# A change to a kernel

A Trainium2 kernel in raw Bass. Each change is traced through the code before it is run; then its result is given, and at the end why.

## The inputs

From the reference program:

~~~python
kernel_name = 'mk_metaformer_d2_conv_nchw1024_r4_d5f992'
~~~

The reference program's inputs, by name, type and shape:

~~~text
x: float32 [4, 256, 24, 24]
L0_conv_global_token: float32 [1, 1, 64]
L0_conv_in_proj_w: float32 [256, 64]
L0_conv_conv_w: float32 [128, 4]
L0_conv_conv_b: float32 [128]
L0_conv_x_proj_w: float32 [36, 128]
L0_conv_dt_proj_w: float32 [128, 4]
L0_conv_dt_proj_b: float32 [128]
L0_conv_A_log: float32 [128, 16]
L0_conv_D: float32 [128]
L0_conv_out_proj_w: float32 [64, 128]
L0_ffn_gate_w: float32 [8, 256]
L0_ffn_w1: float32 [8, 1024, 256]
L0_ffn_w2: float32 [8, 256, 1024]
L1_conv_global_token: float32 [1, 1, 64]
L1_conv_in_proj_w: float32 [256, 64]
L1_conv_conv_w: float32 [128, 4]
L1_conv_conv_b: float32 [128]
L1_conv_x_proj_w: float32 [36, 128]
L1_conv_dt_proj_w: float32 [128, 4]
L1_conv_dt_proj_b: float32 [128]
L1_conv_A_log: float32 [128, 16]
L1_conv_D: float32 [128]
L1_conv_out_proj_w: float32 [64, 128]
L1_ffn_gate_w: float32 [8, 256]
L1_ffn_w13_weight: float32 [8, 1024, 256]
L1_ffn_w2_weight: float32 [8, 256, 512]
~~~

## The kernel

This version passes the check below. Parts that the changes do not touch are left out, as marked.

~~~python
from contextlib import ExitStack, contextmanager
import concourse.bass as bass
from concourse import mybir
F32 = mybir.dt.float32
BF16 = mybir.dt.bfloat16
U32 = mybir.dt.uint32
ALU = mybir.AluOpType
ACT = mybir.ActivationFunctionType
AX = mybir.AxisListType.X
P = 128
BATCH, SIDE = 4, 24
PIX = SIDE * SIDE
TOK = BATCH * PIX
ROWS = 4
PT = ROWS * SIDE
T = 4 * PT
NT = TOK // PT
TPB = PIX // PT
# ... lines 19 to 29 stand in the diff
PACKW = _at
@contextmanager
def semaphores(nc):
    made = []
    def new(name):
        made.append(nc.alloc_semaphore(name))
        return made[-1]
    yield new
    nc.clear_and_free_semaphores(made)
    nc.all_engine_barrier()
def wait(eng, sem, count):
    if isinstance(count, int) and count <= 0:
        return
    eng.wait_ge(sem, count)
def tile_pairs(eng, body):
    body(0)
# ... lines 46 to 58 stand in the diff
        @block.tensor
        def _(pe):
            for q in range(NB + 1):
                if q < NB:
                    wait(pe, sem["cent"], q - 1)
                    for i in range(2):
                        mm = nc.tensor.matmul(ps[:, q % 2, 0:W], ones[:], X[:, i, q * W:(q + 1) * W],
                                              start=(i == 0), stop=(i == 1))
# ... lines 67 to 73 stand in the diff
                                              start=(i == 0), stop=(i == 1))
# ... lines 75 to 164 stand in the diff
        hi = sb("hi", [P, T], BF16)
        mid = sb("mid", [P, T], BF16)
        r1 = sb("r1", [P, T])
# ... lines 168 to 214 stand in the diff
                wait(pe, sem["dbu"], g - 1)
                if n == 0:
# ... lines 217 to 329 stand in the diff
                nc.scalar.copy(hi[0:BC, :], zb_ps[0:BC, :]).then_inc(sem["hi"], 1)
            def b_mid(t):
# ... lines 332 to 337 stand in the diff
                    act.wait_ge(sem["w"], t + 1)
# ... lines 339 to 398 stand in the diff
                                               in1=zb_ps[0:BC, :], op0=ALU.mult, op1=ALU.add
# ... lines 400 to 406 stand in the diff
            def times_b(t, r, n):
                g = t * N + n
                dve.wait_ge(sem["b"], g + 1)
                if n == 0:
                    dve.wait_ge(sem["w"], t + 1)
                wait(dve, sem["scan"], g - NDBU + 1)
                nc.vector.tensor_tensor(dbu[:, n % NDBU, :], w[:, r, :], b_ps(n), ALU.mult).then_inc(sem["dbu"], 1)
            def scan(t, n, slot):
                g = t * N + n
                dve.wait_ge(sem["da"], g + 1)
                dve.wait_ge(sem["dbu"], g + 1)
                wait(dve, sem["hc"], g - N + 1)
                first = h[:, n, T - 1:T] if slot is None else carry[:, slot, n:n + 1] if isinstance(slot, int) \
# ... lines 420 to 509 stand in the diff
D = 256
HALVES = TS // P
class Chain:
    def __init__(self, eng, sem):
        self.eng, self.sem, self.n = eng, sem, 0
    def __call__(self, ins):
        self.n += 1
# ... lines 517 to 523 stand in the diff
            return ctx.enter_context(nc.sbuf_tensor(f"{L}_{name}", shape, dt))
        sem = {k: new(f"{L}_{k}") for k in
               "logit turned rows_a rows_d expo ask_e marks rank chain slots".split()}
        s_sent = [new(f"{L}_sent{k}") for k in range(2)]
        rows = sb("rows", [P, NQ, D])
# ... lines 529 to 531 left out
        one = sb("one", [P, 4, NQ])
        cnt = sb("cnt", [P, 4, E])
        steps = sb("steps", [P, 16])
# ... lines 535 to 537 left out
        block = ctx.enter_context(nc.Block())
# ... lines 539 to 544 left out
        def _(pe):
            for q in range(NQ):
                for i in range(2):
                    mm = nc.tensor.matmul(ps[:, 0, q * E:(q + 1) * E], Xn[:, i, q * P:(q + 1) * P],
                                          gate[:, i * E:(i + 1) * E], start=(i == 0), stop=(i == 1))
            mm.then_inc(sem["logit"], 1)
            for q in range(NQ):
                b = 1 + q % 4
                wait(pe, sem["rows_d"] if q % 2 else sem["rows_a"], (q - 4) // 2 + 1 if q >= 4 else 0)
                for i in range(2):
                    mm = nc.tensor.transpose(ps[:, b, i * P:(i + 1) * P], Xn[:, i, q * P:(q + 1) * P], m["ident"][:])
# ... lines 556 to 558 left out
            nc.tensor.matmul(ps[:, 5, 0:NQ * E], m["ones"][:], mp[:].rearrange(flat), start=False, stop=True)
            nc.tensor.matmul(ps[:, 6, 0:E], m["ones"][:], cnt[:, 3, :], start=True, stop=True).then_inc(sem["rank"], 1)
        @block.scalar
        def _(act):
            for q in range(0, NQ, 2):
                act.wait_ge(sem["turned"], q + 1)
                nc.scalar.copy(rows[:, q, :], ps[:, 1 + q % 4, 0:D]).then_inc(sem["rows_a"], 1)
            act.wait_ge(sem["ask_e"], 1)
            if grouped:
                nc.scalar.activation(sc[:], sc[:], ACT.Exp).then_inc(sem["expo"], 1)
            else:
                nc.scalar.activation(one[:, 1, :], one[:, 0, :], ACT.Exp).then_inc(sem["expo"], 1)
# ... lines 571 to 635 left out
            link(nc.vector.tensor_tensor_scan(cnt[:, 2, :], m["ones"][:, 0:E], cnt[:, 1, :], 0.0, ALU.mult, ALU.add))
# ... lines 637 to 663 left out
def experts(nc, m, L, w1, w2, F, gated):
    ps, ident = m["ps"], m["ident"]
    FB = F // P
    HB = FB // 2 if gated else FB
    with ExitStack() as ctx:
        new = ctx.enter_context(semaphores(nc))
        def sb(name, shape, dt=F32):
            return ctx.enter_context(nc.sbuf_tensor(f"{L}_{name}", shape, dt))
# ... lines 672 to 674 left out
        sem = {k: new(f"{L}_{k}") for k in
               "turned xt hid act up out yev".split()}
# ... lines 677 to 685 left out
        block = ctx.enter_context(nc.Block())
# ... lines 687 to 801 left out
def combine(nc, m, L):
    X, ps = m["X"], m["ps"]
    NB = 4
    with ExitStack() as ctx:
        new = ctx.enter_context(semaphores(nc))
        got = ctx.enter_context(nc.sbuf_tensor(f"{L}_got", [P, NB, 2, D], F32))
        mix = ctx.enter_context(nc.sbuf_tensor(f"{L}_mix", [P, NB, 2, D], F32))
        s_got = [new(f"{L}_got{k}") for k in range(NB)]
        sem = {k: new(f"{L}_{k}") for k in "scaled mixed turned added".split()}
        block = ctx.enter_context(nc.Block())
        @block.gpsimd
        def _(pool):
            for q in range(NQ):
                wait(pool, sem["mixed"], q - NB + 1)
                for s in range(2):
                    nc.gpsimd.indirect_dma_start(
                        out=got[:, q % NB, s, :], out_offset=None, in_=m["ys"],
                        in_offset=bass.IndirectOffsetOnAxis(ap=m["slots"][:, s, q:q + 1], axis=0)
                        ).then_inc(s_got[q % NB], 16)
        @block.scalar
        def _(act):
            for q in range(NQ):
                act.wait_ge(s_got[q % NB], 32 * (q // NB + 1))
                wait(act, sem["mixed"], q - NB + 1)
                nc.scalar.activation(mix[:, q % NB, 0, :], got[:, q % NB, 0, :], ACT.Copy,
                                     scale=m["p01"][:, 0, q:q + 1]).then_inc(sem["scaled"], 1)
        @block.vector
        def _(dve):
            for q in range(NQ + 1):
                if q < NQ:
                    dve.wait_ge(sem["scaled"], q + 1)
                    wait(dve, sem["turned"], q - NB + 1)
                    nc.vector.scalar_tensor_tensor(out=mix[:, q % NB, 1, :], in0=got[:, q % NB, 1, :],
                                                   scalar=m["p01"][:, 1, q:q + 1], in1=mix[:, q % NB, 0, :],
                                                   op0=ALU.mult, op1=ALU.add).then_inc(sem["mixed"], 1)
# ... lines 837 to 843 left out
        def _(pe):
            for q in range(NQ):
                pe.wait_ge(sem["mixed"], q + 1)
                wait(pe, sem["added"], q - 3)
                for i in range(2):
                    mm = nc.tensor.transpose(ps[:, q % 4, i * P:(i + 1) * P], mix[:, q % NB, 1, i * P:(i + 1) * P],
                                             m["ident"][:])
                mm.then_inc(sem["turned"], 1)
def program(nc, inputs, out):
    with ExitStack() as ctx:
        def sb(name, shape, dt=F32):
            return ctx.enter_context(nc.sbuf_tensor(name, shape, dt))
# ... lines 856 to 862 stand in the diff
            "sel": sb("sel", [BC, 2 * N, P], BF16),
            "mask": sb("mask", [P, 2]),
            "tri": sb("tri", [P, P]),
            "iota": sb("iota", [P, 64]),
            "slots": sb("slots", [P, 2, NQ], U32),
# ... lines 868 to 873 stand in the diff
        zero = sb("zero", [P, 2048])
        gates = sb("gates", [P, 2, 2 * E])
        s_load = [ctx.enter_context(nc.semaphore(f"load{k}")) for k in range(10)]
        s_zero = ctx.enter_context(nc.semaphore("zeroed"))
        s_one = ctx.enter_context(nc.semaphore("one"))
        s_out = ctx.enter_context(nc.semaphore("stored"))
        with nc.sbuf_tensor("sel_f", [BC, 2 * N, P], F32) as sel_f, nc.Block() as block:
            @block.sync
            def _(eng):
# ... lines 883 to 886 left out
                for s, (dst, src) in zip(s_load, loads):
                    eng.dma_start(dst, src).then_inc(s, 16)
                eng.wait_ge(s_one, 3)
                rows = 2048 // D * P
# ... lines 891 to 896 left out
                eng.wait_ge(s_zero, 16 * -(-KT * TS // rows))
            @block.vector
            def _(eng):
                nc.vector.memset(zero[:], 0.0).then_inc(s_one, 1)
                nc.vector.memset(m["ones"][:], 1.0).then_inc(s_one, 1)
                nc.vector.memset(m["ones_c"][:], 1.0 / 256).then_inc(s_one, 1)
# ... lines 903 to 909 stand in the diff
            layer_norm(nc, m, f"L{layer}t", 1e-5)
            route(nc, m, f"L{layer}r", gates[:, layer, :], layer == 1)
            experts(nc, m, f"L{layer}e", inputs[f"up{layer}"], inputs[f"down{layer}"], 1024, layer == 1)
            combine(nc, m, f"L{layer}s")
            if STAGES <= 2 * layer + 2:
                break
        with nc.Block() as block:
            @block.sync
            def _(eng):
                eng.dma_start(out, m["X"][:]).then_inc(s_out, 16)
# ... lines 920 to 939 stand in the diff
    put("A", g("A_log"))
    return a
def host_arrays(np, inputs):
# ... lines 943 to 949 stand in the diff
        sel[r, r % 32, :] = 1
    arrays["sel"] = sel
    mask = np.zeros((P, 2), np.float32)
    mask[32:, 0] = -1
    mask[64:, 1] = -1
    arrays["mask"] = mask
    arrays["tri"] = np.triu(np.ones((P, P), np.float32), 1)
    arrays["iota"] = np.tile(np.arange(64, dtype=np.float32), (P, 1))
# ... lines 958 to 968 left out
def kernel(**inputs):
# ... lines 970 to 973 left out
    arrays = host_arrays(np, inputs)
# ... lines 975 to 981 left out
~~~

## The check

Each version is built for the chip and then run in the instruction-level simulator with its race detector on. The run must end, and the outputs must be finite and agree with the reference within bounds. A version can fail by a data race, a semaphore race, a deadlock, NaN or inf, wrong values, a read of memory that it has not written, or a refusal by the build. The simulator fills memory that was never written with NaN and refuses most reads of bytes that still belong to an earlier tile.

## Change 1, to the kernel above

~~~diff
--- before.py
+++ after.py
@@ -19,11 +19,15 @@
 N = 16
 TAPS = 4
 E = 8
-NDBU, NCREP, NHC = 4, 4, 8
+NDBU, NHC = 4, 8
+CN = 4
+PAD = 2
+IMG = PAD + 2 * PIX
+EXP_LN, SILU = "natural_log_exp_and_others", "silu_and_others"
 BC = 96
 PACK = {}
 _at = 0
-for _name, _w in (("in", 512), ("bc", BC), ("out", 256), ("conv_w", 4), ("conv_b", 1), ("dt_b", 1), ("D", 1),
+for _name, _w in (("in_u", 5 * P), ("taps", 5 * P), ("in_z", 2 * P), ("bc", BC), ("out", 2 * P), ("conv_b", 1), ("dt_b", 1), ("D", 1),
                   ("A", N), ("tok", 1), ("xdt", 128), ("dtw", 128)):
     PACK[_name] = (_at, _at + _w)
     _at += _w
@@ -46,13 +50,24 @@
     with eng.Fori(1, NT // 2 - 1) as p:
         body(p)
     body(NT // 2 - 1)
-def layer_norm(nc, m, L, eps):
-    X, Xn, ps, ones = m["X"], m["Xn"], m["ps"], m["ones_c"]
-    W, NB = 384, TOK // 384
+def layer_norm(nc, m, L, eps, tok=None):
+    X, ps, ones = m["X"], m["ps"], m["ones_c"]
+    NB = 2 * BATCH
+    W = TOK // NB
+    seq = tok is not None
+    def block_of(q):
+        if seq:
+            a = (q // 2) * IMG + PAD + (q % 2) * 2 * W
+            return m["Xn"][:, a:a + 2 * W].rearrange("p (h i w) -> p i h w", i=2, w=SIDE)
+        return m["Xn"][:, 0:2 * TOK].rearrange("p (i t) -> p i t", i=2)[:, :, q * W:(q + 1) * W].rearrange(
+            "p i (h w) -> p i h w", w=SIDE)
+    def rows(v):
+        return v.rearrange("p (h w) -> p h w", w=SIDE)
+    def both(v):
+        return rows(v).unsqueeze(1).to_broadcast([P, 2, W // SIDE, SIDE])
     with ExitStack() as ctx:
         new = ctx.enter_context(semaphores(nc))
-        sem = {k: new(f"{L}_{k}") for k in
-               ("mean", "cent", "sq", "var", "ln", "rstd", "norm")}
+        sem = {k: new(f"{L}_{k}") for k in ("mean", "cent", "sq", "var", "ln", "rstd", "norm")}
         sq = ctx.enter_context(nc.sbuf_tensor(f"{L}_sq", [P, 2, 2, W], F32))
         rs = ctx.enter_context(nc.sbuf_tensor(f"{L}_rs", [P, 2, 2, W], F32))
         block = ctx.enter_context(nc.Block())
@@ -67,7 +82,7 @@
                     mm.then_inc(sem["mean"], 1)
                 if q > 0:
                     b = q - 1
-                    pe.wait_ge(sem["sq"], b + 1)
+                    pe.wait_ge(sem["sq"], 2 * b + 2)
                     wait(pe, sem["ln"], b - 1)
                     for i in range(2):
                         mm = nc.tensor.matmul(ps[:, 2 + b % 2, 0:W], ones[:], sq[:, b % 2, i, :],
@@ -75,90 +90,98 @@
                     mm.then_inc(sem["var"], 1)
         @block.vector
         def _(dve):
+            if seq:
+                for b in range(BATCH):
+                    nc.vector.memset(m["Xn"][:, b * IMG:b * IMG + 1], 0.0)
+                    nc.vector.tensor_copy(m["Xn"][:, b * IMG + 1:b * IMG + PAD], tok)
             for q in range(NB + 1):
                 if q < NB:
                     dve.wait_ge(sem["mean"], q + 1)
-                    nc.vector.tensor_tensor(Xn[:, :, q * W:(q + 1) * W], X[:, :, q * W:(q + 1) * W],
-                                            ps[:, q % 2, 0:W].unsqueeze(1).to_broadcast([P, 2, W]),
-                                            ALU.subtract).then_inc(sem["cent"], 1)
+                    nc.vector.tensor_tensor(block_of(q), X[:, :, q * W:(q + 1) * W].rearrange(
+                        "p i (h w) -> p i h w", w=SIDE), both(ps[:, q % 2, 0:W]), ALU.subtract
+                        ).then_inc(sem["cent"], 1)
                 if q > 0:
                     b = q - 1
                     dve.wait_ge(sem["rstd"], b + 1)
-                    nc.vector.tensor_tensor(Xn[:, :, b * W:(b + 1) * W], Xn[:, :, b * W:(b + 1) * W],
-                                            rs[:, b % 2, 0, :].unsqueeze(1).to_broadcast([P, 2, W]),
-                                            ALU.mult).then_inc(sem["norm"], 1)
+                    nc.vector.tensor_tensor(block_of(b), block_of(b), both(rs[:, b % 2, 0, :]), ALU.mult
+                                            ).then_inc(sem["norm"], 1)
         @block.scalar
         def _(act):
-            for q in range(NB):
-                act.wait_ge(sem["cent"], q + 1)
-                wait(act, sem["var"], q - 1)
-                nc.scalar.activation(sq[:, q % 2, :, :], Xn[:, :, q * W:(q + 1) * W], ACT.Square
-                                     ).then_inc(sem["sq"], 1)
-                act.wait_ge(sem["var"], q + 1)
-                wait(act, sem["norm"], q - 1)
-                nc.scalar.activation(rs[:, q % 2, 1, :], ps[:, 2 + q % 2, 0:W], ACT.Ln, bias=eps
-                                     ).then_inc(sem["ln"], 1)
-                act.wait_ge(sem["ln"], q + 1)
-                nc.scalar.activation(rs[:, q % 2, 0, :], rs[:, q % 2, 1, :], ACT.Exp, scale=-0.5
-                                     ).then_inc(sem["rstd"], 1)
-def softplus_steps(nc, act, pool, sem, s, one, ps, bias, u, dt, w, k):
-    def a0():
+            nc.scalar.preload_act_table_set(EXP_LN)
+            for q in range(NB + 1):
+                if q < NB:
+                    act.wait_ge(sem["cent"], q + 1)
+                    wait(act, sem["var"], q - 1)
+                    for i in range(2):
+                        nc.scalar.activation(rows(sq[:, q % 2, i, :]), block_of(q)[:, i], ACT.Square
+                                             ).then_inc(sem["sq"], 1)
+                if q > 0:
+                    b = q - 1
+                    act.wait_ge(sem["var"], b + 1)
+                    wait(act, sem["norm"], b - 1)
+                    nc.scalar.activation(rs[:, b % 2, 1, :], ps[:, 2 + b % 2, 0:W], ACT.Ln, bias=eps
+                                         ).then_inc(sem["ln"], 1)
+                    act.wait_ge(sem["ln"], b + 1)
+                    nc.scalar.activation(rs[:, b % 2, 0, :], rs[:, b % 2, 1, :], ACT.Exp, scale=-0.5
+                                         ).then_inc(sem["rstd"], 1)
+def softplus_steps(nc, act, pool, sem, s, ps, bias, u, dt, w, k):
+    def absolute():
         nc.scalar.activation(s["a"], ps, ACT.Abs, bias=bias).then_inc(sem["abs"], 1)
-    def a1():
+    def relu():
         nc.scalar.activation(s["r"], ps, ACT.Relu, bias=bias).then_inc(sem["relu"], 1)
-    def a2():
+    def decayed():
         act.wait_ge(sem["abs"], k + 1)
         nc.scalar.activation(s["e"], s["a"], ACT.Exp, scale=-1.0).then_inc(sem["e"], 1)
-    def a3():
+    def plus_one():
+        act.wait_ge(sem["e"], k + 1)
+        nc.scalar.activation(s["f"], s["e"], ACT.Identity, bias=1.0).then_inc(sem["f"], 1)
+    def minus_one():
         act.wait_ge(sem["f"], k + 1)
+        nc.scalar.activation(s["g"], s["f"], ACT.Identity, bias=-1.0).then_inc(sem["g"], 1)
+    def log():
         nc.scalar.activation(s["l"], s["f"], ACT.Ln).then_inc(sem["l"], 1)
-    def p0():
-        pool.wait_ge(sem["e"], k + 1)
-        nc.gpsimd.tensor_tensor(s["f"], s["e"], one, ALU.add).then_inc(sem["f"], 1)
-        pool.wait_ge(sem["f"], k + 1)
-        nc.gpsimd.tensor_tensor(s["g"], s["f"], one, ALU.subtract).then_inc(sem["g"], 1)
-    def p1():
-        pool.wait_ge(sem["g"], 4 * k + 1)
-        nc.gpsimd.tensor_tensor(s["g"], s["e"], s["g"], ALU.subtract).then_inc(sem["g"], 1)
+    def lost():
+        pool.wait_ge(sem["g"], k + 1)
+        nc.gpsimd.tensor_tensor(s["a"], s["e"], s["g"], ALU.subtract).then_inc(sem["sum"], 1)
+    def add_log():
+        pool.wait_ge(sem["l"], k + 1)
+        pool.wait_ge(sem["sum"], 3 * k + 1)
+        nc.gpsimd.tensor_tensor(s["e"], s["a"], s["l"], ALU.add).then_inc(sem["sum"], 1)
+    def add_relu():
         pool.wait_ge(sem["relu"], k + 1)
-        pool.wait_ge(sem["g"], 4 * k + 2)
-        nc.gpsimd.tensor_tensor(s["g"], s["g"], s["r"], ALU.add).then_inc(sem["g"], 1)
-    def p2():
-        pool.wait_ge(sem["l"], k + 1)
-        pool.wait_ge(sem["g"], 4 * k + 3)
-        nc.gpsimd.tensor_tensor(dt, s["g"], s["l"], ALU.add).then_inc(sem["g"], 1)
-        pool.wait_ge(sem["g"], 4 * k + 4)
+        pool.wait_ge(sem["sum"], 3 * k + 2)
+        nc.gpsimd.tensor_tensor(dt, s["e"], s["r"], ALU.add).then_inc(sem["sum"], 1)
+    def times_u():
+        pool.wait_ge(sem["sum"], 3 * k + 3)
         nc.gpsimd.tensor_tensor(w, dt, u, ALU.mult).then_inc(sem["w"], 1)
-    return (a0, a1, a2, a3), (p0, p1, p2)
+    return (absolute, relu, decayed, plus_one, minus_one, log), (lost, add_log, add_relu, times_u)
 def mamba(nc, m, L, wp):
     X, Xn, ps, ident = m["X"], m["Xn"], m["ps"], m["ident"]
     def par(name, rows=P):
         a, b = PACK[name]
         return wp[0:rows, a:b]
-    w_in = par("in").rearrange("p (g d) -> p g d", g=4)
+    w_z = par("in_z").rearrange("p (j d) -> p j d", j=2)
     w_out = par("out").rearrange("p (j c) -> p j c", j=2)
+    FOLDS = ((0, 1, 0), (1, 1, 1), (2, 0, 0), (3, 0, 1), (4, 0, 2))
     with ExitStack() as ctx:
         new = ctx.enter_context(semaphores(nc))
         def sb(name, shape, dt=F32):
             return ctx.enter_context(nc.sbuf_tensor(f"{L}_{name}", shape, dt))
-        NAMES = ("u_in z_in upre hist conv u zs xp abs relu e f l g w hi r1 mid parts b c dbu da scan carry "
-                 "crep hc y yz out res const cred").split()
-        sem = {k: new(f"{L}_{k}") for k in NAMES}
-        tsem = {k: new(f"{L}_tok_{k}") for k in
-                ("abs", "relu", "e", "f", "l", "g", "w")}
-        s_tok = new(f"{L}_tok")
-        s_diag = new(f"{L}_diag")
-        s_negA = new(f"{L}_negA")
-        diag = sb("diag", [P, TAPS + 1, P])
+        sem = {k: new(f"{L}_{k}") for k in
+               "u_in z_in u zs xp abs relu e f g l sum w hi r1 mid parts b dbu da scan carry hc y yz out res".split()}
+        tsem = {k: new(f"{L}_tok_{k}") for k in ("abs", "relu", "e", "f", "g", "l", "sum", "w")}
+        s_tok, s_fold, s_negA = new(f"{L}_tok"), new(f"{L}_fold"), new(f"{L}_negA")
+        s_cst = [new(f"{L}_c_stored{r}") for r in range(2)]
+        s_cld = [[new(f"{L}_c_spread{r}{k}") for k in range(N // CN)] for r in range(2)]
+        fold = sb("fold", [P, 5, P])
+        diagD = sb("diagD", [P, P])
         negA = sb("negA", [P, 2, N])
         w_dt = sb("w_dt", [P, P])
-        hist = sb("hist", [P, 2, TAPS - 1])
         carry = sb("carry", [P, 2, N])
         tok = sb("tok", [P, 16])
         ubc = sb("ubc", [P, P])
-        upre = sb("upre", [P, TAPS - 1 + T])
         u = sb("u", [P, 2, T])
-        zs = sb("zs", [P, T])
+        zs = sb("zs", [P, 2, T])
         sp = {k: sb("sp_" + k, [P, T]) for k in "arefgl"}
         dt = sb("dt", [P, 2, T])
         w = sb("w", [P, 2, T])
@@ -168,47 +191,46 @@
         parts = sb("parts", [P, 2, T], BF16)
         dbu = sb("dbu", [P, NDBU, T])
         h = sb("h", [P, N, T])
-        crep = sb("crep", [P, NCREP, T])
+        crep = sb("crep", [P, 2, N, T])
         hc = sb("hc", [P, NHC, T])
         yz = sb("yz", [P, T])
-        one_t = m["ones"][:, 0:1].to_broadcast([P, T])
+        c_rows = m["c_rows"]
         def bank(k, w=T):
             return ps[:, k, 0:w]
         def b_ps(n):
             return bank(n % 2)
-        c_ps, y_ps, ua_ps, zb_ps = bank(2), bank(5), bank(6), bank(7)
+        ua_ps, zb_ps = bank(6), bank(7)
+        y_ps = (bank(2), bank(5))
         def da_ps(n):
             return bank(3 + n % 2)
-        seq = [v.rearrange("p (h i w j) -> p h i w j", i=2, w=SIDE, j=2) for v in (upre[:, TAPS - 1:], zs[:], yz[:])]
-        def quarters(v):
-            return v.rearrange("p (j h w) -> p j h w", j=2, w=SIDE)
+        def js(v):
+            return v.rearrange("p (s j) -> p j s", j=2)
+        def column(t, img, back):
+            return Xn[:, bass.ds(t * (T // 2) + img * PAD + (PAD - back), T // 2)]
         block = ctx.enter_context(nc.Block())
         @block.tensor
         def _(pe):
-            def project_in(out, g, t, sem_out):
-                for i in range(2):
-                    for j in range(2):
-                        mm = nc.tensor.matmul(out[:, (2 * i + j) * PT:(2 * i + j + 1) * PT], w_in[:, g + j, :],
-                                              Xn[:, i, bass.ds(t * PT, PT)], start=True, stop=True)
-                mm.then_inc(sem_out, 1)
-            def u_in(t):
-                wait(pe, sem["relu"], t)
-                wait(pe, sem["abs"], t)
-                project_in(ua_ps, 0, t, sem["u_in"])
-            def z_in(t):
-                wait(pe, sem["res"], t - 1)
-                wait(pe, sem["r1"], t + 1)
-                project_in(zb_ps, 2, t, sem["z_in"])
-            def conv(t, taps):
-                pe.wait_ge(sem["upre"], 2 * t + 2)
-                for k in taps:
-                    mm = nc.tensor.matmul(ua_ps, diag[:, k, :], upre[:, k:k + T], start=(k == 0), stop=(k == TAPS - 1))
-                if TAPS - 1 in taps:
-                    mm.then_inc(sem["conv"], 1)
-            def project_x(t, r):
+            def u_in(t, img, which):
+                if 0 in which:
+                    wait(pe, sem["relu"], t)
+                for k in which:
+                    g, j, back = FOLDS[k]
+                    mm = nc.tensor.matmul(ua_ps[:, j * (T // 2):(j + 1) * (T // 2)], fold[:, g, :],
+                                          column(t, img, back), start=(k in (0, 2)), stop=(k in (1, 4)))
+                if 4 in which:
+                    mm.then_inc(sem["u_in"], 1)
+            def z_in(t, img):
+                wait(pe, sem["res"], t - 2)
+                for j in range(2):
+                    mm = nc.tensor.matmul(zb_ps[:, j * (T // 2):(j + 1) * (T // 2)], w_z[:, j, :],
+                                          column(t, img, 0), start=True, stop=True)
+                mm.then_inc(sem["z_in"], 1)
+            def project_bc(t, r):
                 pe.wait_ge(sem["u"], t + 1)
-                wait(pe, sem["zs"], 2 * t)
+                pe.wait_ge(sem["zs"], t + 1)
                 nc.tensor.matmul(zb_ps[0:BC, :], par("bc"), u[:, r, :], start=True, stop=True).then_inc(sem["xp"], 1)
+            def project_dt(t, r):
+                pe.wait_ge(sem["u"], t + 1)
                 nc.tensor.matmul(ua_ps, w_dt[:], u[:, r, :], start=True, stop=True).then_inc(sem["xp"], 1)
             def spread_b(t, r, n):
                 g = t * N + n
@@ -217,113 +239,79 @@
                     pe.wait_ge(sem["parts"], t + 1)
                 nc.tensor.matmul(b_ps(n), m["sel"][:, n, :], parts[0:BC, r, :], start=True, stop=True
                                  ).then_inc(sem["b"], 1)
-            def spread_c(t, r, n):
-                wait(pe, sem["crep"], t * N + n)
-                nc.tensor.matmul(c_ps, m["sel"][:, N + n, :], parts[0:BC, r, :], start=True, stop=True
-                                 ).then_inc(sem["c"], 1)
             def skip(t, r):
-                wait(pe, sem["yz"], t)
-                nc.tensor.matmul(y_ps, diag[:, TAPS, :], u[:, r, :], start=True, stop=False)
-            def sum_y(t, n):
+                wait(pe, sem["yz"], t - 1)
+                nc.tensor.matmul(y_ps[r], diagD[:], u[:, r, :], start=True, stop=False)
+            def sum_y(t, r, n):
                 pe.wait_ge(sem["hc"], t * N + n + 1)
-                nc.tensor.matmul(y_ps, ident[:], hc[:, n % NHC, :], start=False, stop=(n == N - 1)
+                nc.tensor.matmul(y_ps[r], ident[:], hc[:, n % NHC, :], start=False, stop=(n == N - 1)
                                  ).then_inc(sem["y"], 1)
             def project_out(t):
                 pe.wait_ge(sem["yz"], t + 1)
-                for i in range(2):
-                    for j in range(2):
-                        mm = nc.tensor.matmul(zb_ps[:, i * PT:(i + 1) * PT], w_out[:, j, :], seq[2][:, :, i, :, j],
-                                              start=(j == 0), stop=(j == 1))
+                for j in range(2):
+                    mm = nc.tensor.matmul(zb_ps[:, 0:T // 2], w_out[:, j, :], js(yz[:])[:, j, :],
+                                          start=(j == 0), stop=(j == 1))
                 mm.then_inc(sem["out"], 1)
-            pe.wait_ge(s_diag, TAPS + 2)
             nc.tensor.matmul(bank(0, P), par("xdt", 4), par("dtw", 4), start=True, stop=True).then_inc(s_tok, 1)
-            nc.tensor.matmul(bank(1, 1), w_in[:, 0, :], par("tok"), start=True, stop=True).then_inc(s_tok, 1)
-            pe.wait_ge(s_tok, 6)
+            pe.wait_ge(s_fold, 2)
+            nc.tensor.matmul(bank(1, 1), fold[:, 0, :], par("tok"), start=True, stop=True).then_inc(s_tok, 1)
+            u_in(0, 0, range(5))
+            z_in(0, 0)
+            pe.wait_ge(s_tok, 5)
             nc.tensor.matmul(bank(3, 1), w_dt[:], tok[:, 0:1], start=True, stop=True).then_inc(s_tok, 1)
-            nc.tensor.matmul(bank(4, N), ubc[:], par("bc")[:, 0:N], start=True, stop=True).then_inc(s_tok, 1)
-            u_in(0)
-            conv(0, range(TAPS))
-            project_x(0, 0)
-            pe.wait_ge(s_tok, 9)
+            nc.tensor.matmul(bank(5, N), ubc[:], par("bc")[:, 0:N], start=True, stop=True).then_inc(s_tok, 1)
+            project_bc(0, 0)
+            project_dt(0, 0)
             spread_b(0, 0, 0)
             spread_b(0, 0, 1)
-            spread_c(0, 0, 0)
-            def tile(t, r, last):
+            def tile(t, r, img1, last):
                 first = isinstance(t, int) and t == 0
                 for n in range(N):
                     if n + 2 < N:
                         spread_b(t, r, n + 2)
                     elif not last:
                         spread_b(t + 1, 1 - r, n + 2 - N)
-                    if n + 1 < N:
-                        spread_c(t, r, n + 1)
-                    elif not last:
-                        spread_c(t + 1, 1 - r, 0)
-                    if n == 0:
-                        if not first:
-                            sum_y(t - 1, N - 1)
-                        if not last:
-                            u_in(t + 1)
-                    if n == 1:
-                        z_in(t)
-                    if n == 2 and not last:
-                        conv(t + 1, (0, 1))
-                    if n == 3 and not last:
-                        conv(t + 1, (2, 3))
-                    if n == 4:
-                        skip(t, r)
-                        sum_y(t, 0)
-                    if 5 <= n < 8:
-                        sum_y(t, 2 * n - 9)
-                        sum_y(t, 2 * n - 8)
-                    if n >= 8:
-                        sum_y(t, n - 1)
-                    if n == 6 and not last:
-                        project_x(t + 1, 1 - r)
-                    if n == 10 and not first:
+                    if n >= 2:
+                        if n == 2:
+                            skip(t, r)
+                        sum_y(t, r, n - 2)
+                    elif not first:
+                        sum_y(t - 1, 1 - r, N - 2 + n)
+                    if not last:
+                        if n < 3:
+                            u_in(t + 1, img1, ((0, 1), (2, 3), (4,))[n])
+                        if n == 3:
+                            z_in(t + 1, img1)
+                        if n == 6:
+                            project_bc(t + 1, 1 - r)
+                        if n == 7:
+                            project_dt(t + 1, 1 - r)
+                    if n == 11 and not first:
                         if not last:
                             pe.wait_ge(sem["r1"], t + 2)
-                        wait(pe, sem["zs"], 2 * t + 2)
                         project_out(t - 1)
             def pair(p):
-                tile(2 * p, 0, False)
-                tile(2 * p + 1, 1, isinstance(p, int) and p == NT // 2 - 1)
+                tile(2 * p, 0, p // (TPB // 2), False)
+                tile(2 * p + 1, 1, (p + 1) // (TPB // 2), isinstance(p, int) and p == NT // 2 - 1)
             tile_pairs(pe, pair)
-            sum_y(NT - 1, N - 1)
+            for n in (N - 2, N - 1):
+                sum_y(NT - 1, 1, n)
             pe.wait_ge(sem["res"], NT - 1)
             project_out(NT - 1)
         @block.scalar
         def _(act):
             def steps(t, r):
-                return softplus_steps(nc, act, None, sem, {k: v[:] for k, v in sp.items()}, one_t, ua_ps, par("dt_b"),
+                return softplus_steps(nc, act, None, sem, {k: v[:] for k, v in sp.items()}, ua_ps, par("dt_b"),
                                       None, None, None, t)[0]
-            def u_out(t, slot):
+            def silu(t, r):
                 act.wait_ge(sem["u_in"], t + 1)
-                wait(act, sem["conv"], t)
-                wait(act, sem["hist"], t)
-                nc.scalar.copy(upre[:, 0:TAPS - 1], hist[:, slot, :]).then_inc(sem["const"], 1)
-                for i in range(2):
-                    nc.scalar.copy(seq[0][:, :, i, :, :].rearrange("p h w j -> p j h w"),
-                                   quarters(ua_ps[:, i * 2 * PT:(i + 1) * 2 * PT])).then_inc(sem["upre"], 1)
-                act.wait_ge(sem["upre"], 2 * t + 2)
-                act.wait_ge(sem["const"], t + 1)
-                nc.scalar.copy(hist[:, 1, :], upre[:, T:T + TAPS - 1]).then_inc(sem["hist"], 1)
-            def silu_z(t):
+                wait(act, sem["y"], (t - 2) * N + 1)
+                nc.scalar.activation(js(u[:, r, :]), ua_ps.rearrange("p (j s) -> p j s", j=2), ACT.Silu,
+                                     bias=par("conv_b")).then_inc(sem["u"], 1)
                 act.wait_ge(sem["z_in"], t + 1)
-                wait(act, sem["yz"], t)
-                for i in range(2):
-                    nc.scalar.activation(seq[1][:, :, i, :, :].rearrange("p h w j -> p j h w"),
-                                         quarters(zb_ps[:, i * 2 * PT:(i + 1) * 2 * PT]), ACT.Silu
-                                         ).then_inc(sem["zs"], 1)
-            def silu_u(t, r):
-                act.wait_ge(sem["conv"], t + 1)
-                wait(act, sem["y"], (t - 2) * N + 1)
-                nc.scalar.activation(u[:, r, :], ua_ps, ACT.Silu, bias=par("conv_b")).then_inc(sem["u"], 1)
-            def dt_head(t, r):
-                act.wait_ge(sem["xp"], 2 * t + 2)
-                wait(act, sem["w"], t)
-                steps(t, r)[0]()
-                steps(t, r)[1]()
+                wait(act, sem["yz"], t - 1)
+                nc.scalar.activation(js(zs[:, r, :]), zb_ps.rearrange("p (j s) -> p j s", j=2), ACT.Silu
+                                     ).then_inc(sem["zs"], 1)
             def b_high(t):
                 act.wait_ge(sem["xp"], 2 * t + 1)
                 wait(act, sem["r1"], t)
@@ -332,6 +320,11 @@
                 act.wait_ge(sem["r1"], t + 1)
                 wait(act, sem["parts"], t)
                 nc.scalar.copy(mid[0:BC, :], r1[0:BC, :]).then_inc(sem["mid"], 1)
+            def dt_head(t, r):
+                act.wait_ge(sem["xp"], 2 * t + 2)
+                wait(act, sem["w"], t)
+                steps(t, r)[0]()
+                steps(t, r)[1]()
             def decay(t, r, n):
                 g = t * N + n
                 if n == 0:
@@ -339,60 +332,54 @@
                 wait(act, sem["scan"], g - 1)
                 nc.scalar.activation(da_ps(n), dt[:, r, :], ACT.Exp, scale=negA[:, 0, n:n + 1]
                                      ).then_inc(sem["da"], 1)
-            def copy_c(t, n):
-                g = t * N + n
-                act.wait_ge(sem["c"], g + 1)
-                wait(act, sem["hc"], g + 1 - NCREP)
-                nc.scalar.copy(crep[:, n % NCREP, :], c_ps).then_inc(sem["crep"], 1)
+            nc.scalar.preload_act_table_set(EXP_LN)
             nc.scalar.activation(negA[:, 1, :], par("A"), ACT.Exp).then_inc(s_negA, 1)
             act.wait_ge(s_negA, 1)
             nc.scalar.mul(negA[:, 0, :], negA[:, 1, :], -1.0).then_inc(s_negA, 1)
             act.wait_ge(s_tok, 2)
             nc.scalar.copy(w_dt[:], bank(0, P)).then_inc(s_tok, 1)
-            act.wait_ge(s_diag, TAPS + 2)
-            nc.scalar.copy(hist[:, 0, TAPS - 2:TAPS - 1], bank(1, 1)).then_inc(s_tok, 1)
-            nc.scalar.activation(tok[:, 0:1], bank(1, 1), ACT.Silu, bias=par("conv_b"),
-                                 scale=par("conv_w")[:, TAPS - 1:TAPS]).then_inc(s_tok, 1)
-            act.wait_ge(s_tok, 8)
-            tsteps = softplus_steps(nc, act, None, tsem, {k: tok[:, 2 + q:3 + q] for q, k in enumerate("arefgl")}, m["ones"][:, 0:1],
-                                    bank(3, 1), par("dt_b"), None, None, None, 0)[0]
-            for step in tsteps:
+            nc.scalar.preload_act_table_set(SILU)
+            nc.scalar.activation(tok[:, 0:1], bank(1, 1), ACT.Silu, bias=par("conv_b")).then_inc(s_tok, 1)
+            silu(0, 0)
+            nc.scalar.preload_act_table_set(EXP_LN)
+            b_high(0)
+            dt_head(0, 0)
+            for step in steps(0, 0)[2:]:
+                step()
+            b_mid(0)
+            act.wait_ge(s_tok, 7)
+            for step in softplus_steps(nc, act, None, tsem, {k: tok[:, 2 + q:3 + q] for q, k in enumerate("arefgl")},
+                                       bank(3, 1), par("dt_b"), None, None, None, 0)[0]:
                 step()
             act.wait_ge(s_negA, 2)
-            u_out(0, 0)
-            silu_u(0, 0)
-            b_high(0)
-            dt_head(0, 0)
-            steps(0, 0)[2]()
-            b_mid(0)
-            steps(0, 0)[3]()
-            def tile(t, r, slot, last):
+            def tile(t, r, last):
                 for n in range(N):
                     decay(t, r, n)
-                    copy_c(t, n)
-                    if n == 1 and not last:
-                        u_out(t + 1, slot)
+                    if last:
+                        continue
                     if n == 4:
-                        silu_z(t)
-                        if not last:
-                            silu_u(t + 1, 1 - r)
-                    if not last:
-                        if n == 7:
-                            b_high(t + 1)
-                            dt_head(t + 1, 1 - r)
-                        if n == 8:
-                            steps(t + 1, r)[2]()
-                        if n == 9:
-                            b_mid(t + 1)
-                        if n == 10:
-                            steps(t + 1, r)[3]()
+                        nc.scalar.preload_act_table_set(SILU)
+                        silu(t + 1, 1 - r)
+                        nc.scalar.preload_act_table_set(EXP_LN)
+                    if n == 7:
+                        b_high(t + 1)
+                    if n == 8:
+                        dt_head(t + 1, 1 - r)
+                        steps(t + 1, r)[2]()
+                    if n == 9:
+                        b_mid(t + 1)
+                        steps(t + 1, r)[3]()
+                    if n == 10:
+                        steps(t + 1, r)[4]()
+                        steps(t + 1, r)[5]()
             def pair(p):
-                tile(2 * p, 0, 1, False)
-                tile(2 * p + 1, 1, ((p + 1) % (TPB // 2) + 1) // 2, isinstance(p, int) and p == NT // 2 - 1)
+                tile(2 * p, 0, False)
+                tile(2 * p + 1, 1, isinstance(p, int) and p == NT // 2 - 1)
             tile_pairs(act, pair)
         @block.vector
         def _(dve):
-            def split_one(t):
+            def split_one(t, r, before):
+                wait(dve, s_cst[1 - r], 16 * before)
                 dve.wait_ge(sem["hi"], t + 1)
                 wait(dve, sem["parts"], t)
                 nc.vector.scalar_tensor_tensor(out=r1[0:BC, :], in0=hi[0:BC, :], scalar=m["mask"][0:BC, 0:1],
@@ -400,7 +387,7 @@
                                                ).then_inc(sem["r1"], 1)
             def split_two(t, r):
                 dve.wait_ge(sem["mid"], t + 1)
-                wait(dve, sem["c"], (t - 1) * N)
+                wait(dve, sem["b"], (t - 1) * N)
                 nc.vector.scalar_tensor_tensor(out=parts[0:BC, r, :], in0=mid[0:BC, :], scalar=m["mask"][0:BC, 1:2],
                                                in1=r1[0:BC, :], op0=ALU.mult, op1=ALU.add
                                                ).then_inc(sem["parts"], 1)
@@ -420,90 +407,111 @@
                     else carry[:, bass.ds(slot, 1), n:n + 1].rearrange("p a n -> p (a n)")
                 nc.vector.tensor_tensor_scan(h[:, n, :], da_ps(n), dbu[:, n % NDBU, :], first, ALU.mult, ALU.add
                                              ).then_inc(sem["scan"], 1)
-            def gate(t):
+            def gate(t, r):
                 dve.wait_ge(sem["y"], t * N + N)
-                dve.wait_ge(sem["zs"], 2 * t + 2)
+                dve.wait_ge(sem["zs"], t + 1)
                 wait(dve, sem["out"], t)
-                nc.vector.tensor_tensor(yz[:], zs[:], y_ps, ALU.mult).then_inc(sem["yz"], 1)
+                nc.vector.tensor_tensor(yz[:], zs[:, r, :], y_ps[r], ALU.mult).then_inc(sem["yz"], 1)
             def residual(t):
                 dve.wait_ge(sem["out"], t + 1)
-                x = X[:, :, bass.ds(t * PT, PT)]
-                nc.vector.tensor_tensor(x, x, zb_ps[:, 0:2 * PT].rearrange("p (i t) -> p i t", i=2), ALU.add
+                x = X[:, :, bass.ds(t * PT, PT)].rearrange("p i (h w) -> p i h w", w=SIDE)
+                nc.vector.tensor_tensor(x, x, zb_ps[:, 0:T // 2].rearrange("p (h i w) -> p i h w", i=2, w=SIDE), ALU.add
                                         ).then_inc(sem["res"], 1)
-            for k in range(TAPS):
-                nc.vector.tensor_scalar(diag[:, k, :], ident[:], par("conv_w")[:, k:k + 1], None, ALU.mult
-                                        ).then_inc(s_diag, 1)
-            nc.vector.tensor_scalar(diag[:, TAPS, :], ident[:], par("D"), None, ALU.mult).then_inc(s_diag, 1)
-            nc.vector.memset(hist[:, 0, :], 0.0).then_inc(s_diag, 1)
-            dve.wait_ge(s_tok, 5)
+            nc.vector.tensor_tensor(fold[:].rearrange("p g d -> p (g d)"), par("in_u"), par("taps"), ALU.mult
+                                    ).then_inc(s_fold, 1)
+            nc.vector.tensor_scalar(diagD[:], ident[:], par("D"), None, ALU.mult).then_inc(s_fold, 1)
+            dve.wait_ge(s_tok, 4)
             nc.vector.tensor_scalar(ubc[:], m["ones"][:], tok[:, 0:1], None, ALU.mult).then_inc(s_tok, 1)
-            dve.wait_ge(s_tok, 8)
-            dve.wait_ge(tsem["w"], 1)
-            nc.vector.tensor_scalar(carry[:, 0, :], bank(4, N), tok[:, 9:10], None, ALU.mult).then_inc(s_tok, 1)
-            dve.wait_ge(s_tok, 9)
-            split_one(0)
+            split_one(0, 0, 0)
             split_two(0, 0)
             times_b(0, 0, 0)
-            def tile(t, r, slot, last):
+            dve.wait_ge(s_tok, 7)
+            dve.wait_ge(tsem["w"], 1)
+            nc.vector.tensor_scalar(carry[:, 0, :], bank(5, N), tok[:, 9:10], None, ALU.mult).then_inc(s_tok, 1)
+            dve.wait_ge(s_tok, 8)
+            def tile(t, r, p, slot, last):
                 for n in range(N):
                     if n + 1 < N:
                         times_b(t, r, n + 1)
                     elif not last:
                         times_b(t + 1, 1 - r, 0)
                     scan(t, n, slot)
-                    if n == 2 and not (isinstance(t, int) and t == 0):
-                        gate(t - 1)
+                    if n == 3 and not (isinstance(t, int) and t == 0):
+                        gate(t - 1, 1 - r)
                     if n == 8 and not last:
-                        split_one(t + 1)
+                        split_one(t + 1, 1 - r, p + 1)
                     if n == 10 and not last:
                         split_two(t + 1, 1 - r)
-                    if n == 12 and not (isinstance(t, int) and t == 0):
+                    if n == 13 and not (isinstance(t, int) and t == 0):
                         residual(t - 1)
             def pair(p):
-                tile(2 * p, 0, (p % (TPB // 2) + 1) // 2, False)
+                tile(2 * p, 0, p, (p % (TPB // 2) + 1) // 2, False)
                 last = isinstance(p, int) and p == NT // 2 - 1
-                tile(2 * p + 1, 1, None, last)
+                tile(2 * p + 1, 1, p, None, last)
                 if not last:
                     dve.wait_ge(sem["scan"], (2 * p + 2) * N)
                     nc.vector.tensor_copy(carry[:, 1, :], h[:, :, T - 1]).then_inc(sem["carry"], 1)
                     dve.wait_ge(sem["carry"], p + 1)
             tile_pairs(dve, pair)
-            gate(NT - 1)
+            gate(NT - 1, 1)
             residual(NT - 1)
         @block.gpsimd
         def _(pool):
             def steps(t, r):
-                return softplus_steps(nc, None, pool, sem, {k: v[:] for k, v in sp.items()}, one_t, None, None,
+                return softplus_steps(nc, None, pool, sem, {k: v[:] for k, v in sp.items()}, None, None,
                                       u[:, r, :], dt[:, r, :], w[:, r, :], t)[1]
-            def times_c(t, n):
+            def times_c(t, r, p, n):
                 g = t * N + n
+                if n % CN == 0:
+                    pool.wait_ge(s_cld[r][n // CN], 16 * (p + 1))
+                wait(pool, sem["y"], g - NHC + 1)
                 pool.wait_ge(sem["scan"], g + 1)
-                pool.wait_ge(sem["crep"], g + 1)
-                wait(pool, sem["y"], g - NHC + 1)
-                nc.gpsimd.tensor_tensor(hc[:, n % NHC, :], h[:, n, :], crep[:, n % NCREP, :], ALU.mult
+                nc.gpsimd.tensor_tensor(hc[:, n % NHC, :], h[:, n, :], crep[:, r, n, :], ALU.mult
                                         ).then_inc(sem["hc"], 1)
-            tsteps = softplus_steps(nc, None, pool, tsem, {k: tok[:, 2 + q:3 + q] for q, k in enumerate("arefgl")}, m["ones"][:, 0:1],
-                                    None, None, tok[:, 0:1], tok[:, 8:9], tok[:, 9:10], 0)[1]
-            for step in tsteps:
-                step()
             for step in steps(0, 0):
                 step()
-            def tile(t, r, last):
+            for step in softplus_steps(nc, None, pool, tsem, {k: tok[:, 2 + q:3 + q] for q, k in enumerate("arefgl")},
+                                       None, None, tok[:, 0:1], tok[:, 8:9], tok[:, 9:10], 0)[1]:
+                step()
+            def tile(t, r, p, last):
                 for n in range(N):
-                    times_c(t, n)
+                    times_c(t, r, p, n)
                     if not last:
-                        if n == 8:
+                        if n == 9:
                             steps(t + 1, 1 - r)[0]()
-                        if n == 9:
+                        if n == 10:
                             steps(t + 1, 1 - r)[1]()
                         if n == 11:
                             wait(pool, sem["da"], t * N)
+                            steps(t + 1, 1 - r)[2]()
+                        if n == 12:
                             wait(pool, sem["dbu"], t * N)
-                            steps(t + 1, 1 - r)[2]()
+                            steps(t + 1, 1 - r)[3]()
             def pair(p):
-                tile(2 * p, 0, False)
-                tile(2 * p + 1, 1, isinstance(p, int) and p == NT // 2 - 1)
+                tile(2 * p, 0, p, False)
+                tile(2 * p + 1, 1, p, isinstance(p, int) and p == NT // 2 - 1)
             tile_pairs(pool, pair)
+        @block.sync
+        def _(sp_):
+            def count(v):
+                return v if isinstance(v, int) else sp_.to_reg(v)
+            def spread_c(t, r, p):
+                spread, stored, split = count(16 * p), count(16 * (p + 1)), count(t + 1)
+                used = [count((t - 2) * N + (k + 1) * CN) for k in range(N // CN)]
+                sp_.wait_ge(sem["r1"], split)
+                for k in range(N // CN):
+                    wait(sp_, s_cld[r][k], spread)
+                sp_.dma_start(c_rows[r], r1[N:2 * N, :]).then_inc(s_cst[r], 16)
+                sp_.wait_ge(s_cst[r], stored)
+                for k in range(N // CN):
+                    wait(sp_, sem["hc"], used[k])
+                    src = c_rows[r, k * CN:(k + 1) * CN, :].rearrange("n t -> (n t)").unsqueeze(0).to_broadcast([P, CN * T])
+                    sp_.dma_start(crep[:, r, k * CN:(k + 1) * CN, :].rearrange("p n t -> p (n t)"), src
+                                  ).then_inc(s_cld[r][k], 16)
+            def pair(p):
+                spread_c(2 * p, 0, p)
+                spread_c(2 * p + 1, 1, p)
+            tile_pairs(sp_, pair)
 TS = 256
 KT = (2 * TOK + E * (TS - 1)) // TS
 NQ = TOK // P
@@ -517,7 +525,8 @@
         ins.then_inc(self.sem, 1)
         self.eng.wait_ge(self.sem, self.n)
 def route(nc, m, L, gate, grouped):
-    Xn, ps, iota = m["Xn"], m["ps"], m["iota"]
+    ps, iota = m["ps"], m["iota"]
+    Xn = m["Xn"][:, 0:2 * TOK].rearrange("p (i t) -> p i t", i=2)
     with ExitStack() as ctx:
         new = ctx.enter_context(semaphores(nc))
         def sb(name, shape, dt=F32):
@@ -856,7 +865,7 @@
         m = {
             "ps": ctx.enter_context(nc.psum_tensor("ps", [P, 8, 512], F32)),
             "X": sb("X", [P, 2, TOK]),
-            "Xn": sb("Xn", [P, 2, TOK]),
+            "Xn": sb("Xn", [P, BATCH * IMG]),
             "ident": sb("ident", [P, P]),
             "ones": sb("ones", [P, P]),
             "ones_c": sb("ones_c", [P, P]),
@@ -868,6 +877,7 @@
             "p01": sb("p01", [P, 2, NQ]),
             "tile_e": sb("tile_e", [P, KT], mybir.dt.int32),
             "xs": nc.dram_tensor("slot_rows", (KT * TS, D), F32, kind="Internal").ap(),
+            "c_rows": nc.dram_tensor("c_rows", (2, N, T), F32, kind="Internal").ap(),
             "ys": nc.dram_tensor("slot_results", (KT * TS, D), F32, kind="Internal").ap(),
         }
         wp = sb("wp", [P, 2, PACKW])
@@ -903,7 +913,8 @@
                 eng.wait_ge(s_load[2], 16)
                 nc.vector.tensor_copy(m["sel"][:], sel_f[:]).then_inc(s_one, 1)
         for layer in range(LAYERS):
-            layer_norm(nc, m, f"L{layer}c", 1e-6)
+            a, b = PACK["tok"]
+            layer_norm(nc, m, f"L{layer}c", 1e-6, wp[:, layer, a:b])
             mamba(nc, m, f"L{layer}", wp[:, layer, :])
             if STAGES <= 2 * layer + 1:
                 break
@@ -920,20 +931,23 @@
                 eng.wait_ge(s_out, 16)
 LAYERS = 2
 STAGES = 4
-def pack(np, g, j2):
+def pack(np, g):
     a = np.zeros((P, PACKW), np.float32)
     def put(name, v, r0=0, c0=0):
         a[r0:r0 + v.shape[0], PACK[name][0] + c0:PACK[name][0] + c0 + v.shape[1]] = v
     in_t = g("in_proj_w").T
+    for k, taps in enumerate(((2, 3), (0, 1), (3, None), (1, 2), (None, 0))):
+        for j, tap in enumerate(taps):
+            if tap is not None:
+                put("in_u", in_t[:, :P], 64 * j, P * k)
+                put("taps", np.tile(g("conv_w")[:, tap], (64, 1)), 64 * j, P * k)
     for j in range(2):
-        put("in", in_t[:, :P], 64 * j, P * j)
-        put("in", in_t[:, P:], 64 * j, 2 * P + P * j)
+        put("in_z", in_t[:, P:], 64 * j, P * j)
         put("out", g("out_proj_w").T, 0, P * j + 64 * j)
-    put("tok", g("global_token").reshape(64, 1))
+    put("tok", g("global_token").reshape(64, 1), 64)
     put("bc", np.tile(g("x_proj_w")[4:].T, (1, 3)))
     put("xdt", g("x_proj_w")[:4])
     put("dtw", g("dt_proj_w").T)
-    put("conv_w", g("conv_w"))
     put("conv_b", g("conv_b").reshape(P, 1))
     put("dt_b", g("dt_proj_b").reshape(P, 1))
     put("D", g("D").reshape(P, 1))
@@ -943,7 +957,7 @@
     x = np.asarray(inputs["x"]).reshape(BATCH, 64, 2, 2, PIX)
     arrays = {"x": np.ascontiguousarray(x.transpose(3, 1, 2, 0, 4)).reshape(P, 2, TOK)}
     for l in range(2):
-        arrays[f"pack{l}"] = pack(np, lambda k: np.asarray(inputs[f"L{l}_conv_{k}"]), 2)
+        arrays[f"pack{l}"] = pack(np, lambda k: np.asarray(inputs[f"L{l}_conv_{k}"]))
     arrays["ident"] = np.eye(P, dtype=np.float32)
     sel = np.zeros((BC, 2 * N, P), np.float32)
     for r in range(BC):
~~~

### Trace

1. Hunks in order.
 - Constants: NCREP goes; CN=4, PAD=2 and IMG=1154 arrive. PACK is re-laid with `in_u`, `taps`, `in_z`.
 - `layer_norm`: W becomes 288, NB 8. A padded `Xn` layout and a skewed ScalarE loop appear; `sq` is counted twice per block.
 - `softplus_steps`: +1 and -1 move to ScalarE; `sum` replaces part of `g`.
 - `mamba`: the convolution is folded into the input projection (`fold`). y alternates banks 2 and 5. C goes through DRAM `c_rows` into `crep[P,2,16,384]` on a sync queue, with `s_cst` and `s_cld`.
 - `route`: a 3-D view of `Xn`. `program`: `Xn` becomes [P, 4616], `c_rows` is added. Host: `pack` is rewritten.

2. Space. PACKW = 640+640+256+96+256+1+1+1+16+1+128+128 = 2164, so `wp` takes 17312 B. The mamba tensors sum to about 124224 B, of which `crep` is 49152 and `h` 24576. The globals are about 73.5 KB. The total, near 198 KB, is well under the about 212,800 B usable. The experts' tensors are left out, so their total cannot be formed.

3. Folded convolution values. Column c holds positions 2c (partitions 0-63) and 2c+1 (64-127). For j=1, taps 2,3 meet column c and taps 0,1 column c-1: `(2, 3), (0, 1)` with backs 0 and 1. For j=0, tap 3 meets column c, taps 1,2 column c-1, and tap 0 on the upper half column c-2: `(3, None), (1, 2), (None, 0)` with backs 0,1,2. All match a causal four-tap filter. The pads are zero, and the token sits in rows 64-127 of the second pad column, because `put("tok", ..., 64)`. The token's own convolution uses fold 0, whose upper half carries tap 3.

4. Columns. `t * (T // 2) + img * PAD + (PAD - back)`: t=0 gives 2; t=6, img=1 gives 1156 = 1154+2. Tile 2p passes p//3 for tile 2p+1, and tile 2p+1 passes (p+1)//3 for tile 2p+2. t=23, img=3 ends at 4416+8+192=4616, exactly the width.

5. Accumulation in bank 6. Does the start of fold 2 spoil the j=1 half? The j=1 group has stopped at k=1; clearing bits leaves its data. Folds 3 and 4 only add to the j=0 half, and `project_dt` comes at n=7. No harm is done.

6. Layer norm. Block q=1 starts at column 2+576; 576 = 12*2*24 agrees with the view [P,2,12,24]. PE waits `sq` at 2b+2, two squares per block. `sq` reuse waits `var` at q-1, `rs` reuse waits `norm` at b-1, and bank 2+b%2 waits `ln`. VectorE at q issues cent(q), then waits rstd(q-1). ScalarE does squares(q), then ln(q-1), and PE does mean(q), then var(q-1), so no cycle forms. Three free dimensions fit the three-dimension tensor_tensor form, since the partition count is carried apart. The pad writes have no increment; their readers are in the next block, behind this block's end and the semaphore clear with its barrier.

7. The `abs` wait is gone from `u_in`. Can PE overwrite bank 6 while Abs reads it? `wait(pe, sem["relu"], t)` counts Relu, issued after Abs on ScalarE, whose queue the Trainium skill gives as strict FIFO. The wait on the later read covers the earlier one.

8. Bank 7. At tile t the order is z_in(t+1) at n=3, project_bc(t+1) at 6, project_out(t-1) at 11. z_in(t+1) waits `res` at t-1, which is residual(t-2). project_bc waits `zs`. project_out waits `r1` at t+2 and `yz` at t. In the last tile there is no z_in; `yz` at 23 comes from gate(22), which VectorE issues after residual(21). For t=0 and 1 the skipped `res` wait is covered by `parts` in `spread_b`.

9. Banks 2 and 5. skip(t) waits `yz` at t-1, so gate(t-2) has read that bank. Bank 5 first holds the token product; skip(1) comes after sum_y of tile 0, whose `hc` follows scans issued after `dve.wait_ge(s_tok, 8)`. The read is ordered.

10. Startup counts of `s_tok`: PE 1,2; ScalarE 3,4; VectorE 5; PE 6,7; VectorE 8. The waits at 2, 4, 5, 7 and 8 each need a complete prefix. ScalarE reaches 7 only after b_mid(0), which needs split_one(0), behind 4 alone. PE posts 6 and 7 before project_bc(0). VectorE's times_b(0,0) needs `w` at 1; GpSimd runs steps(0,0) before the token's chain. No cycle.

11. C path. With mask 0 on rows 0-31, `r1` rows 16-31 are the fp32 C values, so the store reads the right data. Tile 2p waits `r1` at 2p+1, stores, waits 16(p+1), then loads four groups. May split_one(t+1) overwrite `r1` early? It waits `s_cst[1 - r]` for 16(p+1), with its r flipped, thus tile t's store. May the next store overwrite `c_rows[r]` under a load? It waits all four `s_cld[r][k]` at 16p. May a load overwrite `crep` in use? `used[k]` = (t-2)*16+4(k+1) counts precisely the last reader. For t=4, k=0 that is 36, product n=3 of tile 2. Each semaphore has one DMA in flight, so 16 means landed.

12. Softplus buffers. `lost` writes `a` after `g`, which follows Exp's read. `add_log` overwrites `e` after `sum` 3k+1 and after `l`. The next Abs and Relu wait `w`, behind all of these. `add_relu` waits `da` at t*16 for `dt[1-r]`, and `times_u` waits `dbu` at t*16 for `w[1-r]`.

13. Other reuse. `u[r]`: `y` at (t-2)*16+1 covers the skip, and the earlier `w` wait of dt_head(t-1) covers times_u(t-2). `zs` and `yz` wait their gate and `out`. `parts` waits `b` at (t-1)*16, now the only reader.

14. Middle-tile liveness. VectorE n=3 gate(t-1) needs sum_y(t-1,15) at PE n=1. ScalarE n=4 silu(t+1) needs `yz` at t, from that gate. PE n=6 needs that silu. ScalarE n=7 feeds split_one at VectorE n=8, which precedes b_mid at ScalarE n=9. GpSimd n=9 waits `g` from ScalarE n=10, which needs only scan(t,8). GpSimd n=12 feeds `times_b(t + 1, 1 - r, 0)` at VectorE n=15. It progresses.

15. Builder calls. `preload_act_table_set` and `to_reg` are new in printed lines, and the Trainium skill does not say how they behave. It does name a set holding both exp and ln.

16. Weighing. No printed line yields a race, a stuck wait or a wrong value. The riskiest new access is the store from `r1` racing its rewrite, closed by `wait(dve, s_cst[1 - r], 16 * before)`. What remains is the unprinted code and a refusal by the build, neither shown; the forecast is a pass.

Verdict before the run: it passes the check (chance of passing: 76 in 100).

### Result

The version passed the check.

## Why change 1 passed

A near version failed with a data race:

~~~text
PsumBankConflict: PSUM bank conflict (core 0): DVE READ(ps) and the earlier Activation WRITE(ps) both use PSUM bank 4, partitions 0-31, and nothing orders them: the earlier instruction is Activation instruction #54 and engine DVE is only synchronized with Activation instructions through #52.
Prior Instruction I-992 : ACT Activation out=[dt.float32@ps_set+2048:[[4096, 128], [1, 384]]] in=[dt.float32@L0_dt_set:[[768, 128], [1, 384]], 0, dt.float32@L0_negA_set+1:[[32, 128], [1, 1]], 0] func=ActivationFunctionType.Exp  update:S[L0_da]++1
[cut]
~~~

From that version to this one:

~~~diff
--- before.py
+++ after.py
@@ -221,5 +221,5 @@
                     mm.then_inc(sem["u_in"], 1)
             def z_in(t, img):
-                wait(pe, sem["res"], t - 1)
+                wait(pe, sem["res"], t - 2)
                 for j in range(2):
                     mm = nc.tensor.matmul(zb_ps[:, j * (T // 2):(j + 1) * (T // 2)], w_z[:, j, :],
@@ -260,5 +260,5 @@
             pe.wait_ge(s_tok, 5)
             nc.tensor.matmul(bank(3, 1), w_dt[:], tok[:, 0:1], start=True, stop=True).then_inc(s_tok, 1)
-            nc.tensor.matmul(bank(4, N), ubc[:], par("bc")[:, 0:N], start=True, stop=True).then_inc(s_tok, 1)
+            nc.tensor.matmul(bank(5, N), ubc[:], par("bc")[:, 0:N], start=True, stop=True).then_inc(s_tok, 1)
             project_bc(0, 0)
             project_dt(0, 0)
@@ -428,5 +428,5 @@
             dve.wait_ge(s_tok, 7)
             dve.wait_ge(tsem["w"], 1)
-            nc.vector.tensor_scalar(carry[:, 0, :], bank(4, N), tok[:, 9:10], None, ALU.mult).then_inc(s_tok, 1)
+            nc.vector.tensor_scalar(carry[:, 0, :], bank(5, N), tok[:, 9:10], None, ALU.mult).then_inc(s_tok, 1)
             dve.wait_ge(s_tok, 8)
             def tile(t, r, p, slot, last):
~~~

The place most easily broken is the token's B product, which must stay in PSUM until VectorE forms the first `carry`. The passing version puts it in `bank(5, N)`. The next writer there is `skip(1)`. PE reaches it only after tile 0's `sum_y`, which waits on `hc`, hence on scans issued behind `dve.wait_ge(s_tok, 8)`.

The near version used `bank(4, N)`, which is also `da_ps(1)`. In the message, `ps_set+2048` is 4 × 512 (bank 4), and `Exp` with `L0_negA_set+1` is `decay(0, 0, 1)`. Its `wait(act, sem["scan"], g - 1)` has count 0 and is skipped, so nothing holds ScalarE behind the VectorE read. That read is likely the `carry` `tensor_scalar`; the message is cut.

The kernel before the change also used bank 4. There `split_one(0)` followed `dve.wait_ge(s_tok, 9)`, so `b_mid(0)`, waiting on `r1`, kept ScalarE back. The change moves `split_one(0)` ahead of the `carry` read and loses that order.

The deciding rule is in the message and on the PSUM skill page: two engines on one bank and quadrant must be ordered. The missing order comes from the code.

The trace in hindsight. The forecast was right. Step 9 decided it: it follows the token product in bank 5 to `skip(1)` and closes the read with `s_tok` at 8. It does not ask who else writes the low banks during startup, which is where the near version's reported race lay. The other differing line, `wait(pe, sem["res"], t - 1)`, is a separate fault that the message does not report: in tile 1, `z_in(2)` at n=3 would wait for `residual(0)`, which needs `project_out(0)`, issued by PE only at n=11 of that tile.

Step 14 is false in "which needs only scan(t,8)". ScalarE's n=10 also sits behind `b_mid(t+1)` at n=9, which waits `r1` at t+2, that is `split_one(t+1)` and its `s_cst` wait. No cycle follows, because that store needs only `r1` at t+1 and loads and `hc` counts of earlier tiles.

The `parts` wait that step 8 rests on stands under the printed guard `if n == 0:`. Step 2 left the experts' space open and step 15 the builder calls; the pass settles both for build and simulator. The chip is not run.

To carry over. When startup work is reordered, list for each PSUM bank holding a startup result the next writer on every engine and the next reader on every other engine, and find a wait of nonzero count, an explicit drain or a barrier that puts it after the read; first-trip waits that are skipped give no order.
